# A change to a kernel

A Trainium2 kernel in raw Bass. Each change is traced through the code before it is run; then its result is given, and at the end why.

## The inputs

The reference program's inputs, by name, type and shape:

~~~text
L0_attn_x: float32 [1, 4096, 256]
L0_attn_ln_w: float32 [256]
L0_attn_ln_b: float32 [256]
L0_attn_W_in: float32 [256, 768]
L0_attn_conv_w: float32 [384, 3]
L0_attn_A: float32 [16, 16]
L0_attn_Bm: float32 [16, 384]
L0_attn_Cm: float32 [384, 16]
L0_attn_W_out: float32 [384, 256]
L0_ffn_sim_matrix: float32 [256, 16]
L0_ffn_gates: float32 [16]
L0_ffn_q_proj: float32 [16, 256, 128]
L0_ffn_k_proj: float32 [16, 256, 128]
L0_ffn_v_proj: float32 [16, 256, 128]
L0_ffn_o_proj: float32 [16, 128, 256]
L0_c: float32 [1, 256]
L0_wmod: float32 [256, 1536]
~~~

## The kernel

This version passes the check below. Parts that the changes do not touch are left out, as marked.

~~~python
from contextlib import ExitStack
import concourse.bass as bass
from concourse import mybir
F32 = mybir.dt.float32
F32R = mybir.dt.float32r
ALU = mybir.AluOpType
ACT = mybir.ActivationFunctionType
AX_X = mybir.AxisListType.X
def adaln_block_kernel(nc, x, ln_w, ln_b, w_in, conv_w, a_mat, a_mat_t, bm_t, cm_t, w_out,
                       sim, gates, q_proj, k_proj, v_proj, o_proj, cond, wmod, out):
    P = 128
    N, C = x.shape
    KC = C // P
    INNER = w_in.shape[1] // 2
    FI = INNER // P
    S = a_mat.shape[0]
    TAPS = conv_w.shape[1]
    E, _, H = q_proj.shape
    BT = 512
    TT = BT // P
    NB = N // BT
    NT = N // P
# ... lines 23 to 39 left out
    def wait(eng, sem, value):
        if not isinstance(value, int) or value > 0:
            eng.wait_ge(sem, value)
    class Link:
# ... lines 44 to 48 left out
        def done(self, ins):
            ins.then_inc(self.sem, 1)
            self.n += 1
        def wait(self):
            self.eng.wait_ge(self.sem, self.base + self.n)
# ... lines 54 to 66 left out
    with ExitStack() as whole:
# ... lines 68 to 71 left out
        def sem(name):
            return whole.enter_context(nc.semaphore(name))
        sb = alloc(whole)
        ident = sb("ident", [P, P])
        ones_f = sb("ones_f", [P, P])
        ones_r = sb("ones_r", [1, P], F32R)
        modv = sb("modv", [P, 6, C])
# ... lines 79 to 81 left out
        ps = whole.enter_context(nc.psum_tensor("ps", [P, 8, 512], F32))
# ... lines 83 to 101 left out
        xt = carve([TT, C])
        hb = carve([TT, C])
        sg = carve([FI, BT])
        n2 = carve([TT, C], at=2 * X2_COLS)
        ht = carve([KC, BT], at=3 * X2_COLS)
        h2 = carve([TT, C])
        x2 = carve([TT, C])
        gy = carve([FI, BT])
        h2t = carve([KC, BT])
        wmod_at = taken[0]
        data = carve([FI, BT + TAPS - 1])
        cv = carve([FI, BT])
        wmod_ld = carve([KC, 6 * C], at=wmod_at)
        win = carve([KC, 2 * INNER], at=5 * X2_COLS)
        cm_ld = carve([INNER], at=4 * X2_COLS)[0:3 * S]
        c_bc = carve([KC, P], at=4 * X2_COLS + INNER)
        simt = carve([KC, E], at=4 * X2_COLS + INNER + KC * P)
        powers_t = carve([2, P], at=4 * X2_COLS + INNER + KC * P + KC * E)
        w_third = carve([KC, 3, H], at=6 * X2_COLS + FI * BT)
        assert 2 * N <= taken[0]
        memory_r = sb("memory_r", [P, 4 * INNER * KC + 4 * KC * BT], F32R)
        WIN_COLS, XT_COLS = KC * 2 * INNER, KC * BT
        win_hi = memory_r[:, 0:WIN_COLS].rearrange("p (k n) -> p k n", k=KC)
        win_lo = memory_r[:, WIN_COLS:2 * WIN_COLS].rearrange("p (k n) -> p k n", k=KC)
        xt_parts = memory_r[:, 2 * WIN_COLS:].rearrange("p (q l k n) -> p q l k n", q=2, l=2, k=KC)
        xt_hi = [xt_parts[:, q, 0] for q in range(2)]
        xt_lo = [xt_parts[:, q, 1] for q in range(2)]
# ... lines 129 to 134 left out
        w_hi = sb("w_hi", [P, KC, E, 3, H], F32R)
        w_lo = sb("w_lo", [P, KC, E, 3, H], F32R)
        wst = sb("wst", [P, 2, KC, 3, H])
# ... lines 138 to 142 left out
        sn = sb("sn", [P, KC, E])
        sim_sq = sb("sim_sq", [P, KC, E])
        sig_gates = sb("sig_gates", [P, E])
        col_inv = sb("col_inv", [P, E])
        half_e = sb("half_e", [P, E])
        wout = sb("wout", [P, FI, C])
        cm_parts = sb("cm_parts", [3 * S, INNER], F32R)
        rank = sb("rank", [P, TT, E])
        c_col = sb("c_col", [P, KC])
        c_sig = sb("c_sig", [P, KC])
        lnw = sb("lnw", [P, KC])
        lnb = sb("lnb", [P, KC])
        cw = sb("cw", [P, FI, TAPS])
# ... lines 156 to 182 left out
        w_sum = sb("w_sum", [P, TT, 1])
        g_tmp = w_all[:].rearrange("p n e -> p (n e)").rearrange("p (g c) -> p g c", g=2)
        carriers = sem("carriers")
        params_in = sem("params_in")
        zeroed = sem("zeroed")
# ... lines 188 to 194 stand in the diff
        pool_const = sem("pool_const")
        sig_ready = sem("sig_ready")
        win_hi_ready = sem("win_hi_ready")
        cm_hi_ready = sem("cm_hi_ready")
        pre_dve = sem("pre_dve")
# ... lines 200 to 202 left out
        mod_mm = sem("mod_mm")
        mod_copied = sem("mod_copied")
        mod_ready = sem("mod_ready")
        parts_ready = sem("parts_ready")
        colnorm_mm = sem("colnorm_mm")
        col_ss = sem("col_ss")
        pow_mm = sem("pow_mm")
        pow_ready = sem("pow_ready")
# ... lines 211 to 216 left out
        ht_ready = sem("ht_ready")
        ht_lo_ready = sem("ht_lo_ready")
# ... lines 219 to 268 left out
        max_red = sem("max_red")
        h_scaled = sem("h_scaled")
        win_free = sem("win_free")
        STEPS = TT * E
        MOE_BANKS, QK_BANK = 4, 7
# ... lines 274 to 280 stand in the diff
        def w_arrived(eng, e):
            eng.wait_ge(w_in_sem[W_STAGE[e]], 16 * 3 * (W_STAGE[:e].count(W_STAGE[e]) + 1))
        MAX_FROM, MAX_EARLY = 6, TT * (KG - 1)
        SCAN_AT = {1 + 2 * k: k for k in range(SCAN)}
        PE_TRANSPOSE_N2, PE_Y, PE_OUT, PE_PROJECT, PE_TRANSPOSE_H2, PE_LOGITS, PE_BU = 19, 24, 27, 31, 40, 44, 49
# ... lines 286 to 294 left out
        def pw_m(k, shift=0):
            return powers[:, k, pad - S * shift:pad - S * shift + P]
        with nc.Block() as block:
            @block.sync
            def _(sp):
# ... lines 300 to 311 stand in the diff
                    (bmt[:], bm_t.rearrange("(f p) s -> p f s", p=P)),
                    (wout[:], w_out.rearrange("(f p) n -> p f n", p=P)),
                ] + cm_rows
                assert len(params) == N_PARAMS
# ... lines 316 to 318 left out
                for g in range(NB):
                    rows = slice(S * g, S * g + S)
# ... lines 321 to 391 left out
            def _(pool):
# ... lines 393 to 397 left out
                nc.gpsimd.memset(ones_f[:], 1.0).then_inc(pool_const, 1)
                pool.wait_ge(pool_const, 1)
                nc.gpsimd.affine_select(out=ident[:], in_=ones_f[:], compare_op=ALU.is_equal, fill=0.0, base=0,
# ... lines 401 to 405 left out
                def inv_std(i, p, n):
                    pool.wait_ge(mv_ready, upto(i, p, 2, n + 1))
                    link_a.done(nc.gpsimd.tensor_tensor(var_eps[:, n], mv[:, n, :, 1], eps[:], ALU.add))
# ... lines 409 to 414 left out
                def low_hidden(i, p):
                    pool.wait_ge(ht_ready, upto(i, p, 1, 1))
                    nc.gpsimd.tensor_tensor(xt_lo[1 - p], ht, xt_hi[1 - p].bitcast(F32), ALU.subtract
                                            ).then_inc(ht_lo_ready, 1)
                def second_norm(i, p):
                    link_b.block(i, p)
                    pool.wait_ge(mv2_ready, upto(i, p, 1, 1))
                    link_b.done(nc.gpsimd.tensor_tensor(var_eps[:, 2], mv[:, 2, :, 1], eps[:], ALU.add))
                    link_b.wait()
                    nc.gpsimd.tensor_tensor(rs[:, 2], var_eps[:, 2], minus_half[:], ALU.pow).then_inc(rs2_ready, 1)
                def residual(i, p):
                    pool.wait_ge(n2_ready, upto(i, p, 1, 1))
                    ga = modv[:, 2:3, :].to_broadcast([P, TT, C])
# ... lines 428 to 431 left out
                    nc.gpsimd.tensor_tensor(x2, xt, hb, ALU.add).then_inc(r_ready, 1)
# ... lines 433 to 435 left out
                def row_norms(i, p):
# ... lines 437 to 439 left out
                    link_b.done(nc.gpsimd.tensor_scalar(sumsq[:], sumsq[:], 1e-24, None, ALU.max))
# ... lines 441 to 444 left out
                    nc.gpsimd.tensor_tensor(xt_lo[p], h2t, xt_hi[p].bitcast(F32), ALU.subtract
                                            ).then_inc(xlo_ready, 1)
                first_norms(0, 0)
                pool.wait_ge(col_ss, 1)
                nc.gpsimd.tensor_tensor(col_inv[:], col_inv[:], half_e[:], ALU.pow).then_inc(col_inv_ready, 1)
                pool.wait_ge(win_free, 1)
# ... lines 451 to 468 left out
                    if ahead:
                        pieces(ahead, following(i, p), (i + 1, p))
                slots(pool, slot)
            @block.scalar
# ... lines 473 to 487 stand in the diff
                        nc.scalar.copy(w_hi[:, :, e], w_staged[W_STAGE[e]]).then_inc(w_hi_ready, 1)
                def hidden(i, p):
                    act.wait_ge(n2_transposed, upto(i, p, 1, 1))
                    wait(act, moe_mm, upto(i, p, STEPS, -2 * STEPS))
                    for k in range(KC):
                        nc.scalar.activation(ht[:, k], ps[:, X1 + k, :], ACT.Identity,
                                             bias=lnb[:, k:k + 1], scale=lnw[:, k:k + 1])
                        ins = nc.scalar.activation(xt_hi[1 - p][:, k], ps[:, X1 + k, :], ACT.Identity,
                                                   bias=lnb[:, k:k + 1], scale=lnw[:, k:k + 1])
                    ins.then_inc(ht_ready, 1)
                def data_out(i, p, first=False):
# ... lines 499 to 505 stand in the diff
                        nc.scalar.copy(data[:, :, 0:TAPS - 1], data[:, :, BT:BT + TAPS - 1]).then_inc(halo_ready, 1)
                        act.wait_ge(halo_ready, upto(i, p, 1, 0))
                    evacuate_projection(0, FI, i, p)
                def gates_out(i, p):
                    wait(act, out_mm, upto(i, p, 1, 0))
                    evacuate_projection(FI, 2 * FI, i, p)
                def evacuate_projection(f0, f1, i, p):
                    for f in range(f0, f1):
                        act.wait_ge(proj_mm, upto(i, p, 2 * FI, f + 1))
                        src = ps[:, X0 + (f + 2) % 3, :]
                        if f < FI:
                            nc.scalar.copy(data[:, f, TAPS - 1:], src)
                            nc.scalar.mul(cv[:, f], src, cw[:, f, TAPS - 1:TAPS]).then_inc(proj_evac, 1)
                        else:
                            nc.scalar.activation(gy[:, f - FI], src, ACT.Sigmoid).then_inc(proj_evac, 1)
                def conv_sigmoid(i, p):
                    act.wait_ge(conv_ready, upto(i, p, 1, 1))
                    wait(act, bu_mm, upto(i, p, 1, 0))
                    act.wait_ge(ht_lo_ready, upto(i, p, 1, 1))
                    nc.scalar.activation(sg, cv, ACT.Sigmoid).then_inc(csig_ready, 1)
                def bu_store(i, p):
                    act.wait_ge(bu_mm, upto(i, p, 1, 1))
                    wait(act, bu_out, upto(i, p, 16, 0))
                    nc.scalar.copy(bu[:], ps[0:S, X1, :]).then_inc(bu_ready, 1)
# ... lines 530 to 532 left out
                def row_squares(i, p):
# ... lines 534 to 536 left out
                    for t in range(TT):
                        ins = nc.scalar.activation(h2t[:, t // 2, (t % 2) * C:(t % 2 + 1) * C], h2[:, t], ACT.Square,
                                                   accum_out=sumsq[:, t:t + 1])
                    ins.then_inc(sumsq_ready, 1)
                def x_parts(i, p):
                    act.wait_ge(h2_transposed, upto(i, p, 1, 1))
                    act.wait_ge(sumsq_ready, upto(i, p, 1, 1))
                    src = ps[:, X1:X1 + 2, :]
                    nc.scalar.copy(h2t, src)
# ... lines 546 to 548 left out
                    nc.scalar.copy(xt_hi[p], src).then_inc(h2t_ready, 1)
# ... lines 550 to 552 left out
                def evacuate(i, p, t):
                    act.wait_ge(qk_mm, upto(i, p, TT, t + 1))
                    wait(act, qk_out[t % 2], upto(i, p, 16 * TT // 2, 16 * (t // 2)))
                    nc.scalar.copy(qk_st[:, t % 2], ps[:, QK_BANK, 0:2 * P].rearrange("p (a n) -> p a n", a=2)
                                   ).then_inc(qk_ready, 1)
                    act.wait_ge(qk_ready, upto(i, p, TT, t + 1))
                    cols = bass.ds(i * (2 * BT) + p * BT + t * P, P)
                    act.dma_start(qk_dram[:, :, cols], qk_st[:, t % 2]).then_inc(qk_out[t % 2], 16)
                    act.dma_start(v_dram[cols, :], acc[:, t % 2, 2 * H:]).then_inc(v_out[t % 2], 16)
                def last_tile(t):
                    tile, cols = NT - TT + t, slice(N - BT + t * P, N - BT + (t + 1) * P)
                    act.wait_ge(qk_mm, tile + 1)
                    act.wait_ge(qk_out[t % 2], 16 * (tile // 2))
                    nc.scalar.copy(v_all[:, tile], acc[:, t % 2, 2 * H:])
                    nc.scalar.copy(k_t[:, cols], ps[:, QK_BANK, P:2 * P])
                    ins = nc.scalar.copy(k_hi[:, cols], ps[:, QK_BANK, P:2 * P])
                    if t == TT - 1:
                        ins.then_inc(k_hi_ready, 1)
# ... lines 571 to 578 stand in the diff
                split_w(3, 6)
                bu_store(0, 0)
                def pieces(ahead, c, a, tile):
                    if ahead >= 2:
                        hidden(*a)
# ... lines 584 to 597 left out
                hidden(0, 1)
                split_w(6, 9)
                data_out(0, 1)
                split_w(9, 12)
                conv_sigmoid(0, 1)
                gates_out(0, 1)
                split_w(12, 14)
# ... lines 605 to 608 left out
                split_w(14, E)
                exp(0, 0)
                def slot(i, p, ahead):
                    if ahead:
                        pieces(ahead, following(i, p), (i + 1, p), lambda t: evacuate(i, p, t))
                    else:
                        act.wait_ge(q_in, 16)
                        act.wait_ge(moe_mm, (NB - 1) * STEPS)
                        nc.scalar.copy(q_hi[:, 0], q_st[:, 0]).then_inc(q_hi_ready, 1)
                        for t in range(TT):
                            for g in (2 * t, 2 * t + 1):
                                if g < NB - 1:
                                    act.wait_ge(kv_in[g], 32)
                                    nc.scalar.copy(k_hi[:, g * BT:(g + 1) * BT], k_t[:, g * BT:(g + 1) * BT]
# ... lines 623 to 632 left out
            def _(dve):
                link, more = Link(dve, dve_a, DVE_A), Link(dve, dve_b, DVE_B)
                taps = Link(dve, conv_link, TAPS - 2)
                tt, tr, ts = nc.vector.tensor_tensor, nc.vector.tensor_reduce, nc.vector.tensor_scalar
                def split_w(e0, e1):
                    for e in range(e0, e1):
                        dve.wait_ge(w_hi_ready, e + 1)
                        tt(w_lo[:, :, e], w_staged[W_STAGE[e]], w_hi[:, :, e].bitcast(F32), ALU.subtract
                           ).then_inc(w_lo_ready, 1)
                def stats(src, n, chain):
                    for t in range(TT):
                        ins = nc.vector.bn_stats(bst[:, n, t], src[:, t])
                    chain.done(ins)
# ... lines 646 to 650 left out
                def normalize(dst, src, n):
                    for t in range(TT):
                        ins = ts(dst[:, t], src[:, t], mv[:, n, t, 0:1], rs[:, n, t:t + 1], ALU.subtract, ALU.mult)
                    return ins
                def modulate(dst, src, n, first):
                    for t in range(TT):
                        ins = nc.vector.scalar_tensor_tensor(out=dst[:, t], in0=src[:, t], scalar=mv[:, n, t, 0:1],
                                                             in1=modv[:, first], op0=ALU.subtract, op1=ALU.mult)
                    return ins
                def shift(dst, n, second):
                    for t in range(TT):
                        ins = nc.vector.scalar_tensor_tensor(out=dst[:, t], in0=dst[:, t], scalar=rs[:, n, t:t + 1],
                                                             in1=modv[:, second], op0=ALU.mult, op1=ALU.add)
                    return ins
                def norm_piece(n, i, p):
                    if n == 0:
                        link.block(i, p)
                        dve.wait_ge(x_in, upto(i, p, 16, 16))
                        stats(xt, 0, link).then_inc(mv_ready, 1)
                    elif n == 1:
                        wait(dve, r_ready, upto(i, p, 1, 0))
                        dve.wait_ge(mv_ready, upto(i, p, 2, 1))
                        link.done(modulate(hb, xt, 0, 1))
                    elif n == 2:
                        link.wait()
                        dve.wait_ge(rs_ready, upto(i, p, 2, 1))
                        link.done(shift(hb, 0, 0))
                    elif n == 3:
                        link.wait()
                        stats(hb, 1, link).then_inc(mv_ready, 1)
                    else:
                        wait(dve, bu_mm, upto(i, p, 1, 0))
                        dve.wait_ge(rs_ready, upto(i, p, 2, 2))
                        normalize(n2, hb, 1).then_inc(n2_ready, 1)
                def conv_piece(j, i, p):
                    if j == 0:
                        taps.block(i, p)
                        dve.wait_ge(proj_evac, upto(i, p, 2 * FI, FI))
                    else:
                        taps.wait()
                    for f in range(FI):
                        ins = nc.vector.scalar_tensor_tensor(out=cv[:, f], in0=data[:, f, j:j + BT],
                                                             scalar=cw[:, f, j:j + 1], in1=cv[:, f],
                                                             op0=ALU.mult, op1=ALU.add)
                    if j < TAPS - 2:
                        taps.done(ins)
                    else:
                        ins.then_inc(conv_ready, 1)
# ... lines 699 to 716 left out
                def gate_times_y(i, p):
                    dve.wait_ge(y_mm, upto(i, p, 1, 1))
                    dve.wait_ge(proj_evac, upto(i, p, 2 * FI, 2 * FI))
                    tt(gy, gy, ps[:, X0:X0 + FI, :], ALU.mult).then_inc(gy_ready, 1)
# ... lines 721 to 723 left out
                def x2_piece(n, i, p):
                    if n == 0:
# ... lines 726 to 728 left out
                        tt(x2, x2, out_ps, ALU.add).then_inc(x2_ready, 1)
# ... lines 730 to 751 left out
                def route_piece(n, i, p):
                    link = more
                    if n == 0:
                        dve.wait_ge(logits_mm, upto(i, p, 1, 1))
                        dve.wait_ge(inv_norm_ready, upto(i, p, 1, 1))
                        op(tt(lg[:], ps[:, X0, 0:TT * E].rearrange("p (t e) -> p t e", e=E),
                              wide(inv_norm[:].rearrange("p (t a) -> p t a", a=1)), ALU.mult))
                        link.wait()
                        op(tt(lg[:], lg[:], wide(sig_gates[:].rearrange("p (a e) -> p a e", a=1)), ALU.subtract))
                    elif n == 1:
                        link.wait()
                        ts(gated[:], lg[:], 0.0, None, ALU.max)
                        ts(hard[:], lg[:], 0.0, None, ALU.is_gt)
# ... lines 765 to 767 left out
                    elif n == 2:
                        link.wait()
                        tt(shifted[:], gated[:], wide(g_max[:]), ALU.subtract).then_inc(shifted_ready, 1)
                        ts(inactive[:], g_max[:], 0.0, None, ALU.is_le)
                        op(tt(pick[:], lg[:], wide(top[:]), ALU.is_equal))
                        link.wait()
                        op(tt(pick[:], pick[:], rank[:], ALU.mult))
                    elif n == 3:
# ... lines 776 to 778 left out
                        op(tt(first_hot[:], rank[:], wide(top[:]), ALU.is_equal))
                    elif n == 4:
                        link.wait()
                        op(nc.vector.scalar_tensor_tensor(out=lg_rest[:], in0=first_hot[:], scalar=-1e30,
                                                          in1=lg[:], op0=ALU.mult, op1=ALU.add))
                        link.wait()
                        op(tr(top[:], lg_rest[:], AX_X, ALU.max))
                    elif n == 5:
                        link.wait()
                        op(tt(pick[:], lg_rest[:], wide(top[:]), ALU.is_equal))
                        link.wait()
                        op(tt(pick[:], pick[:], rank[:], ALU.mult))
                    elif n == 6:
# ... lines 792 to 794 left out
                        op(tt(pick[:], rank[:], wide(top[:]), ALU.is_equal))
                    elif n == 7:
                        link.wait()
                        op(tt(pick[:], pick[:], first_hot[:], ALU.add))
                        link.wait()
                        op(tt(pick[:], pick[:], wide(inactive[:]), ALU.mult))
                        link.wait()
                        op(tt(pick[:], pick[:], hard[:], ALU.add))
                    elif n == 8:
                        dve.wait_ge(exp_ready, upto(i, p, 1, 1))
                        link.wait()
                        op(tt(pick[:], pick[:], shifted[:], ALU.mult))
                        link.wait()
                        op(tr(w_sum[:], pick[:], AX_X, ALU.add))
                    elif n == 9:
# ... lines 810 to 812 left out
                        op(tt(w_cur[:, p], pick[:], wide(w_sum[:]), ALU.mult))
# ... lines 814 to 817 left out
                def piece(n, kind, c, a, ahead):
                    if kind == "norm" and ahead >= 2:
                        norm_piece(n, *a)
                    elif kind == "conv" and ahead >= 2:
                        conv_piece(n, *a)
# ... lines 823 to 830 left out
                def max_piece(n):
                    g, t = divmod(n, TT)
                    dve.wait_ge(max_mm, n + 1)
                    tr(mx[:, t, g:g + 1], ps[:, X0 + n % 2, :], AX_X, ALU.max).then_inc(max_red, 1)
                def pow_copy(k):
                    dve.wait_ge(pow_mm, k)
                    nc.vector.tensor_copy(powers[:, k, pad:], ps[:, QK_BANK, 0:P])
                    nc.vector.tensor_copy(powers_t[:, k % 2], ps[:, QK_BANK, P:2 * P]).then_inc(pow_ready, 1)
                pre = Link(dve, pre_dve, 0)
                norm_piece(0, 0, 0)
                dve.wait_ge(sig_ready, 1)
                pre.done(tt(c_sig[:], c_sig[:], c_col[:], ALU.mult))
                pre.wait()
# ... lines 844 to 877 stand in the diff
                pre.wait()
                for n, g in enumerate((2, 5)):
                    nc.vector.scalar_tensor_tensor(out=modv[:, g], in0=modv[:, g], scalar=-1.0,
                                                   in1=modv[:, g], op0=ALU.mult, op1=ALU.max)
                    ins = ts(g_tmp[:, n], g_tmp[:, n], -1.0, None, ALU.add)
                pre.done(ins)
                pre.wait()
                for n, g in enumerate((2, 5)):
# ... lines 886 to 901 stand in the diff
                   ).then_inc(parts_ready, 1)
# ... lines 903 to 909 stand in the diff
                    ins = tt(sn[:, k], simt[:, k], col_inv[:], ALU.mult)
                ins.then_inc(sn_ready, 1)
                for k in range(SCAN):
                    scan_step(k, 0, 0)
                    if k < 3:
                        split_w(3 + k, 4 + k)
                    elif SCAN - 4 <= k < SCAN - 1:
                        split_w(6 + k - (SCAN - 4), 7 + k - (SCAN - 4))
                state_parts(0, 0)
                gate_times_y(0, 0)
                for n in range(TAPS - 1):
                    conv_piece(n, 0, 1)
                split_w(9, 12)
                for n in range(X2_PIECES):
                    x2_piece(n, 0, 0)
                split_w(12, E)
                for n in range(ROUTE_PIECES):
                    route_piece(n, 0, 0)
                def slot(i, p, ahead):
                    c, a = following(i, p), (i + 1, p)
                    dve.wait_ge(w_ready, upto(i, p, 1, 1))
                    for s in range(STEPS):
# ... lines 932 to 934 left out
                        if e == 0:
# ... lines 936 to 940 left out
                            ts(dst, src, w, None, ALU.mult).then_inc(moe_acc, 1)
                        else:
                            dve.wait_ge(moe_acc, upto(i, p, STEPS, s))
                            nc.vector.scalar_tensor_tensor(out=dst, in0=src, scalar=w, in1=dst,
                                                           op0=ALU.mult, op1=ALU.add).then_inc(moe_acc, 1)
# ... lines 946 to 954 left out
                                route_piece(s - DVE_ROUTE, *c)
                        elif s >= MAX_FROM and (s - MAX_FROM) % 2 == 1 and (s - MAX_FROM) // 2 < MAX_EARLY:
                            max_piece((s - MAX_FROM) // 2)
                slots(dve, slot)
# ... lines 959 to 975 stand in the diff
                    nc.tensor.matmul(ps[:, QK_BANK, 0:P], mt, m, start=True, stop=True)
                    nc.tensor.matmul(ps[:, QK_BANK, P:2 * P], m, mt, start=True, stop=True).then_inc(pow_mm, 1)
                def n2_transposes(i, p):
                    pe.wait_ge(n2_ready, upto(i, p, 1, 1))
                    for k in range(KC):
                        for t in range(TT):
                            ins = nc.tensor.transpose(ps[:, X1 + k, t * P:(t + 1) * P],
                                                      n2[:, t, k * P:(k + 1) * P], ident[:])
                    ins.then_inc(n2_transposed, 1)
                def project(f, i, p, early=False):
                    if f == 0:
                        pe.wait_ge(ht_lo_ready, upto(i, p, 1, 1))
# ... lines 988 to 992 left out
                    cols = slice(f * P, (f + 1) * P)
                    for k in range(KC):
                        for n, (a, b) in enumerate(((win_hi, xt_hi), (win_hi, xt_lo), (win_lo, xt_hi))):
                            ins = nc.tensor.matmul(ps[:, X0 + (f + 2) % 3, :], a[:, k, cols], b[1 - p][:, k, :],
                                                   start=(k == 0 and n == 0), stop=(k == KC - 1 and n == 2))
                    ins.then_inc(proj_mm, 1)
                def input_term(i, p, first=False):
# ... lines 1000 to 1003 left out
                    for f in range(FI):
                        ins = nc.tensor.matmul(ps[0:S, X1, :], bmt[:, f, :], sg[:, f, :],
                                               start=(f == 0), stop=(f == FI - 1))
                    ins.then_inc(bu_mm, 1)
                def carry_piece(i, p):
                    pe.wait_ge(w_ready, upto(i, p, 1, 0))
                    pe.wait_ge(s_parts_ready, upto(i, p, 1, 0))
                    nc.tensor.matmul(ps[0:S, X0, P:P + 1], powers[:, 0, pad + P - S:pad + P],
                                     scan_s[SCAN % 2][:, GT - 1:GT], start=True, stop=True).then_inc(carry_mm, 1)
                def scan_piece(k, i, p, first=False):
# ... lines 1014 to 1020 left out
                    src, dst = scan_s[k % 2], ps[:, X0, (k % 2) * GT:(k % 2 + 1) * GT]
# ... lines 1022 to 1027 left out
                def y_piece(i, p, ahead):
                    pe.wait_ge(st_in, upto(i, p, 48, 48))
                    pe.wait_ge(bu_ready, upto(i, p, 1, 1))
                    if ahead >= 2:
                        pe.wait_ge(ht_ready, upto(i, p, 1, 2))
                    for f in range(FI):
                        ins = nc.tensor.matmul(ps[:, X0 + f, :], cm_parts[:, f * P:(f + 1) * P], st_parts[:],
                                               start=True, stop=True)
                    ins.then_inc(y_mm, 1)
                def out_piece(i, p):
                    pe.wait_ge(gy_ready, upto(i, p, 1, 1))
                    for t in range(TT):
                        dst = ps[:, X0 + t // 2, (t % 2) * C:(t % 2 + 1) * C]
# ... lines 1041 to 1044 left out
                def h2_transposes(i, p):
# ... lines 1046 to 1048 left out
                    for k in range(KC):
                        for t in range(TT):
                            ins = nc.tensor.transpose(ps[:, X1 + k, t * P:(t + 1) * P],
                                                      h2[:, t, k * P:(k + 1) * P], ident[:])
                    ins.then_inc(h2_transposed, 1)
                def logits_piece(i, p):
                    pe.wait_ge(h2t_ready, upto(i, p, 1, 1))
                    for t in range(TT):
                        for k in range(KC):
                            ins = nc.tensor.matmul(ps[:, X0, t * E:(t + 1) * E], h2t[:, k, t * P:(t + 1) * P],
                                                   sn[:, k, :], start=(k == 0), stop=(k == KC - 1))
                    ins.then_inc(logits_mm, 1)
                def qk_transposes(i, p, t):
                    pe.wait_ge(moe_acc, upto(i, p, STEPS, (t + 1) * E))
                    wait(pe, qk_ready, upto(i, p, TT, t))
                    nc.tensor.transpose(ps[:, QK_BANK, 0:P], acc[:, t % 2, 0:H], ident[:])
                    nc.tensor.transpose(ps[:, QK_BANK, P:2 * P], acc[:, t % 2, H:2 * H], ident[:]).then_inc(qk_mm, 1)
                def max_piece(n):
                    g, t = divmod(n, TT)
                    if n == 0:
                        pe.wait_ge(q_hi_ready, 1)
                    pe.wait_ge(k_hi_ready, g + 1)
                    if n >= 2:
# ... lines 1072 to 1093 stand in the diff
                    scan_piece(k, 0, 0, first=True)
                for f in range(FI):
                    project(f, 0, 1, early=True)
                pe.wait_ge(parts_ready, 1)
                pe.wait_ge(wout_ready, 1)
# ... lines 1099 to 1109 left out
                def slot(i, p, ahead):
                    c, a = following(i, p), (i + 1, p)
                    pe.wait_ge(xlo_ready, upto(i, p, 1, 1))
                    for s in range(STEPS):
                        t, e = divmod(s, E)
                        wait(pe, moe_acc, upto(i, p, STEPS, s - MOE_BANKS + 1))
                        rows = slice(t * P, (t + 1) * P)
                        for k in range(KC):
                            for n, (x_part, w_part) in enumerate(((xt_hi, w_hi), (xt_hi, w_lo), (xt_lo, w_hi))):
                                ins = nc.tensor.matmul(
                                    ps[:, s % MOE_BANKS, 0:H3], x_part[p][:, k, rows],
                                    w_part[:, k, e].rearrange("p t h -> p (t h)"),
                                    start=(k == 0 and n == 0), stop=(k == KC - 1 and n == 2))
# ... lines 1123 to 1158 left out
        o_hi = sb("o_hi", [P, E, C], F32R)
        o_lo = sb("o_lo", [P, E, C], F32R)
# ... lines 1161 to 1171 left out
        y = carve([2, C], at=2 * N + 4 * BT)
        yo = carve([2, C], at=2 * N + 4 * BT + 2 * C)
        x2b = sb("x2b", [P, TT, C])
# ... lines 1175 to 1240 left out
        with nc.Block() as block:
# ... lines 1242 to 1260 left out
            def _(pool):
                def finish_tile(i, p, t):
                    pool.wait_ge(y_acc, upto(i, p, TT * E, (t + 1) * E))
                    wait(pool, out_done[t % 2], upto(i, p, 16 * TT // 2, 16 * (t // 2)))
                    nc.gpsimd.tensor_tensor(yo[:, t % 2], y[:, t % 2], modv[:, 5], ALU.mult).then_inc(yo_scaled, 1)
# ... lines 1266 to 1268 left out
                    nc.gpsimd.tensor_tensor(yo[:, t % 2], yo[:, t % 2], x2b[:, t], ALU.add).then_inc(yo_ready, 1)
# ... lines 1270 to 1284 left out
                def finish():
                    done = 0
                    for j in range(NT):
# ... lines 1288 to 1293 left out
                        if j % PAIRS == ACT_PAIRS[0]:
                            wait(pool, tail_joined, t - 1)
                            nc.gpsimd.tensor_tensor(total, halves[0], halves[1], ALU.add).then_inc(tail_summed, 1)
                            done += 1
                        else:
                            for n in range(2):
                                pool.wait_ge(tail_summed, done)
                                nc.gpsimd.tensor_tensor(total, total, halves[n], ALU.add).then_inc(tail_summed, 1)
# ... lines 1302 to 1304 left out
            def _(act):
# ... lines 1306 to 1308 left out
                def split_q(i, p):
                    act.wait_ge(q_in, upto(i, p, 16, 16))
                    nc.scalar.copy(q_hi[:, p], q_st[:, p]).then_inc(q_hi_ready, 1)
                def split_v(g):
                    if g < NB - 1:
                        act.wait_ge(kv_in[g], 32)
                    nc.scalar.copy(v_hi[:, g * TT:(g + 1) * TT], v_all[:, g * TT:(g + 1) * TT]).then_inc(v_hi_ready, 1)
                def max_row(i, p):
                    act.wait_ge(neg_mm, upto(i, p, 1, 1))
                    nc.scalar.copy(neg_row[:, p], ps[0:1, NEG_BANK, :]).then_inc(neg_row_ready, 1)
# ... lines 1319 to 1326 left out
                def body(i, p, first, last):
                    more = not last and not (isinstance(i, int) and i == NB // 2 - 1)
                    for j in range(NT):
# ... lines 1330 to 1335 left out
                        if first and O_FROM <= j < O_FROM + E // 2:
                            pair = slice(2 * (j - O_FROM), 2 * (j - O_FROM) + 2)
                            nc.scalar.copy(o_hi[:, pair], o_stage[:, pair]).then_inc(o_hi_ready, 1)
# ... lines 1339 to 1353 left out
                    nc.scalar.copy(ot_hi[:, p], ps[:, O_BANK + p, :]).then_inc(ot_hi_ready, 1)
# ... lines 1355 to 1374 left out
            def _(dve):
# ... lines 1376 to 1412 left out
                def low_part(i, p, j):
                    dve.wait_ge(p_hi_ready, upto(i, p, NT, j + 1))
                    wait(dve, pv_mm, upto(i, p, NT, last_user(j)))
                    nc.vector.tensor_tensor(p_lo[:, j % PB], pf[:, j % PB], p_hi[:, j % PB].bitcast(F32),
                                            ALU.subtract).then_inc(p_lo_ready, 1)
                def accumulate(i, p, j):
                    t, pair = divmod(j, PAIRS)
                    dve.wait_ge(o_mm, upto(i, p, NT, j + 1))
                    for n in range(2):
# ... lines 1422 to 1426 left out
                        else:
                            dve.wait_ge(y_acc, upto(i, p, TT * E, t * E + e))
                            nc.vector.scalar_tensor_tensor(out=y[:, t % 2], in0=src, scalar=w, in1=y[:, t % 2],
                                                           op0=ALU.mult, op1=ALU.add).then_inc(y_acc, 1)
                def low_output(i, p):
                    dve.wait_ge(ot_hi_ready, upto(i, p, 1, 1))
                    nc.vector.tensor_tensor(ot_lo[:, p], ps[:, O_BANK + p, :], ot_hi[:, p].bitcast(F32),
                                            ALU.subtract).then_inc(ot_lo_ready, 1)
# ... lines 1435 to 1463 left out
                def finish():
# ... lines 1465 to 1468 left out
                    def join(t, chain):
# ... lines 1470 to 1475 left out
                        nc.vector.tensor_tensor(yo[:, t % 2], y[:, t % 2], modv[:, 5], ALU.mult).then_inc(yo_scaled, 1)
# ... lines 1477 to 1479 left out
                        nc.vector.tensor_tensor(yo[:, t % 2], yo[:, t % 2], x2b[:, t], ALU.add).then_inc(yo_ready, 1)
                    for j in range(NT):
# ... lines 1482 to 1485 left out
                        for n in range(2):
# ... lines 1487 to 1495 left out
                            else:
                                dve.wait_ge(tail_acc, chain)
                                nc.vector.scalar_tensor_tensor(out=y[:, t % 2], in0=src, scalar=w, in1=y[:, t % 2],
                                                               op0=ALU.mult, op1=ALU.add).then_inc(tail_acc, 1)
# ... lines 1500 to 1621 left out
~~~

## The check

Each version is built for the chip and then run in the instruction-level simulator with its race detector on. The run must end, and the outputs must be finite and agree with the reference within bounds. A version can fail by a data race, a semaphore race, a deadlock, NaN or inf, wrong values, a read of memory that it has not written, or a refusal by the build. The simulator fills memory that was never written with NaN and refuses most reads of bytes that still belong to an earlier tile.

## Change 1, to the kernel above

~~~diff
--- before.py
+++ after.py
@@ -188,7 +188,8 @@
         a_in = sem("a_in")
         x_in = sem("x_in")
         cond_in = sem("cond_in")
-        wmod_in = sem("wmod_in")
+        wmod_in = [sem(f"wmod_in{n}") for n in range(3)]
+        win_in = sem("win_in")
         w_in_sem = [sem(f"w_in{n}") for n in range(3)]
         w_hi_ready = sem("w_hi_ready")
         w_lo_ready = sem("w_lo_ready")
@@ -274,7 +275,7 @@
         X0, X1, X2 = 4, 5, 6
         DVE_A, DVE_B, POOL_A, POOL_B = 4, 23, 2, 2
         DVE_ROUTE = 46
-        N_PARAMS = 11
+        N_PARAMS = 10
         W_STAGE = [e % 3 if e < E - 4 else e % 2 for e in range(E)]
         def w_user(e):
             return max([n for n in range(e) if W_STAGE[n] == W_STAGE[e]] + [-1])
@@ -300,12 +301,16 @@
                 xv = tok_view(x)
                 sp.dma_start(c_col[:], cond).then_inc(cond_in, 16)
                 sp.dma_start(xt, xv[:, 0:TT, :]).then_inc(x_in, 16)
-                sp.dma_start(wmod_ld, wmod.rearrange("(k p) n -> p k n", p=P)).then_inc(wmod_in, 16)
+                for n in range(3):
+                    cols = slice(n * 2 * C, (n + 1) * 2 * C)
+                    sp.dma_start(wmod_ld[:, :, cols], wmod.rearrange("(k p) n -> p k n", p=P)[:, :, cols]
+                                 ).then_inc(wmod_in[n], 16)
+                    if n == 0:
+                        sp.dma_start(win, w_in.rearrange("(k p) n -> p k n", p=P)).then_inc(win_in, 16)
                 cm_rows = [(cm_ld[n * S:(n + 1) * S, :], cm_t) for n in range(3)]
                 params = [
                     (lnw[:], ln_w),
                     (lnb[:], ln_b),
-                    (win, w_in.rearrange("(k p) n -> p k n", p=P)),
                     (simt, sim.rearrange("(k p) e -> p k e", p=P)),
                     (sig_gates[:], gates.rearrange("(a e) -> a e", a=1).to_broadcast([P, E])),
                     (cw[:], conv_w.rearrange("(f p) j -> p f j", p=P)),
@@ -473,15 +478,16 @@
             def _(act):
                 act.wait_ge(cond_in, 16)
                 nc.scalar.activation(c_sig[:], c_col[:], ACT.Sigmoid).then_inc(sig_ready, 1)
+                act.wait_ge(win_in, 16)
+                nc.scalar.copy(win_hi, win).then_inc(win_hi_ready, 1)
+                act.wait_ge(mod_mm, 2)
+                nc.scalar.copy(modv[:, 3], ps[:, X1, C:2 * C])
+                nc.scalar.copy(modv[:, 2], ps[:, X1, 0:C]).then_inc(mod_copied, 1)
                 act.wait_ge(pool_const, 2)
                 nc.scalar.copy(ones_r[:], ones_f[0:1, :])
                 act.wait_ge(params_in, 16 * N_PARAMS)
                 nc.scalar.activation(sig_gates[:], sig_gates[:], ACT.Sigmoid)
-                nc.scalar.copy(win_hi, win).then_inc(win_hi_ready, 1)
                 nc.scalar.copy(cm_parts[:], cm_ld).then_inc(cm_hi_ready, 1)
-                act.wait_ge(mod_mm, 1)
-                nc.scalar.copy(modv[:, 3], ps[:, X1, C:2 * C])
-                nc.scalar.copy(modv[:, 2], ps[:, X1, 0:C]).then_inc(mod_copied, 1)
                 def split_w(e0, e1):
                     for e in range(e0, e1):
                         w_arrived(act, e)
@@ -499,7 +505,7 @@
                     wait(act, conv_ready, upto(i, p, 1, 0))
                     wait(act, u_ready, upto(i, p, 1, 0))
                     if first:
-                        act.wait_ge(mod_mm, 1)
+                        act.wait_ge(mod_mm, 3)
                         nc.scalar.mul(data[:, :, 0:TAPS - 1], ident[:, 0:FI * (TAPS - 1)].rearrange(
                             "p (f j) -> p f j", f=FI), 0.0)
                     else:
@@ -571,8 +577,8 @@
                     nc.scalar.copy(qk_st[:, t % 2, 0], ps[:, QK_BANK, 0:P]).then_inc(qk_ready, 1)
                     act.wait_ge(qk_ready, tile + 1)
                     act.dma_start(qk_dram[:, 0, cols], qk_st[:, t % 2, 0]).then_inc(qk_out[t % 2], 16)
+                hidden(0, 0)
                 split_w(0, 3)
-                hidden(0, 0)
                 data_out(0, 0, first=True)
                 gates_out(0, 0)
                 conv_sigmoid(0, 0)
@@ -844,34 +850,31 @@
                 for k in range(KC):
                     ins = nc.vector.tensor_copy(c_bc[:, k, :], c_sig[:, k:k + 1].to_broadcast([P, P]))
                 pre.done(ins)
+                dve.wait_ge(mod_mm, 1)
+                ts(modv[:, 1], ps[:, X0, C:2 * C], 1.0, None, ALU.add)
+                pre.done(nc.vector.tensor_copy(modv[:, 0], ps[:, X0, 0:C]))
+                pre.wait()
+                norm_piece(1, 0, 0)
+                norm_piece(2, 0, 0)
+                norm_piece(3, 0, 0)
+                dve.wait_ge(mod_mm, 3)
+                nc.vector.tensor_copy(modv[:, 5], ps[:, X2, C:2 * C])
+                ts(modv[:, 4], ps[:, X2, 0:C], 1.0, None, ALU.add)
+                dve.wait_ge(win_hi_ready, 1)
+                tt(win_lo, win, win_hi.bitcast(F32), ALU.subtract).then_inc(win_free, 1)
+                norm_piece(4, 0, 0)
                 dve.wait_ge(a_in, 16 * 2 * NB)
                 dve.wait_ge(pool_const, 2)
                 for blk in (powers[:, 0, pad:], powers_t[:, 0]):
                     ins = tt(blk, blk, ident[:], ALU.add)
                 ins.then_inc(pow_ready, 1)
+                dve.wait_ge(ht_ready, 1)
+                tt(xt_lo[1], ht, xt_hi[1].bitcast(F32), ALU.subtract).then_inc(ht_lo_ready, 1)
+                pow_copy(1)
                 dve.wait_ge(params_in, 16 * N_PARAMS)
                 pre.done(tt(sim_sq[:], simt, simt, ALU.mult))
-                dve.wait_ge(mod_mm, 1)
-                ts(modv[:, 1], ps[:, X0, C:2 * C], 1.0, None, ALU.add)
-                nc.vector.tensor_copy(modv[:, 0], ps[:, X0, 0:C])
-                nc.vector.tensor_copy(modv[:, 5], ps[:, X2, C:2 * C])
-                pre.done(ts(modv[:, 4], ps[:, X2, 0:C], 1.0, None, ALU.add))
+                dve.wait_ge(mod_copied, 1)
                 pre.wait()
-                norm_piece(1, 0, 0)
-                dve.wait_ge(colnorm_mm, 1)
-                ts(col_inv[:], ps[:, QK_BANK, 0:E], 1e-24, None, ALU.max).then_inc(col_ss, 1)
-                norm_piece(2, 0, 0)
-                pow_copy(1)
-                norm_piece(3, 0, 0)
-                pow_copy(2)
-                dve.wait_ge(win_hi_ready, 1)
-                tt(win_lo, win, win_hi.bitcast(F32), ALU.subtract).then_inc(win_free, 1)
-                norm_piece(4, 0, 0)
-                for k in range(3, 5):
-                    pow_copy(k)
-                dve.wait_ge(ht_ready, 1)
-                tt(xt_lo[1], ht, xt_hi[1].bitcast(F32), ALU.subtract).then_inc(ht_lo_ready, 1)
-                dve.wait_ge(mod_copied, 1)
                 for n, g in enumerate((2, 5)):
                     ins = ts(g_tmp[:, n], modv[:, g], 0.0, 2.0, ALU.is_ge, ALU.mult)
                 pre.done(ins)
@@ -886,16 +889,21 @@
                     ins = nc.vector.scalar_tensor_tensor(out=modv[:, g], in0=modv[:, g], scalar=0.25,
                                                          in1=g_tmp[:, n], op0=ALU.max, op1=ALU.mult)
                 ins.then_inc(mod_ready, 1)
-                split_w(0, 3)
-                for n in range(TAPS - 1):
-                    conv_piece(n, 0, 0)
+                for k in range(2, 5):
+                    pow_copy(k)
+                    split_w(k - 2, k - 1)
                 pow_copy(5)
+                conv_piece(0, 0, 0)
+                pow_copy(6)
+                conv_piece(1, 0, 0)
+                pow_copy(7)
+                dve.wait_ge(colnorm_mm, 1)
+                ts(col_inv[:], ps[:, QK_BANK, 2 * P:2 * P + E], 1e-24, None, ALU.max).then_inc(col_ss, 1)
                 norm_piece(0, 0, 1)
                 dve.wait_ge(csig_ready, 1)
                 tt(sg, sg, cv, ALU.mult).then_inc(u_ready, 1)
                 for n in range(1, 4):
                     norm_piece(n, 0, 1)
-                pow_copy(6)
                 dve.wait_ge(cm_hi_ready, 1)
                 third = slice(2 * S, 3 * S)
                 tt(cm_parts[third, :], cm_ld[third, :], cm_parts[third, :].bitcast(F32), ALU.subtract
@@ -903,7 +911,6 @@
                 dve.wait_ge(mod_ready, 1)
                 tt(wout[:], wout[:], modv[:, 2:3, :].to_broadcast([P, FI, C]), ALU.mult).then_inc(wout_ready, 1)
                 norm_piece(4, 0, 1)
-                pow_copy(7)
                 pow_copy(8)
                 dve.wait_ge(col_inv_ready, 1)
                 for k in range(KC):
@@ -959,17 +966,19 @@
             @block.tensor
             def _(pe):
                 pe.wait_ge(pre_dve, 2)
-                pe.wait_ge(wmod_in, 16)
-                for b in range(3):
+                for n in range(3):
+                    pe.wait_ge(wmod_in[n], 16)
                     for k in range(KC):
-                        ins = nc.tensor.matmul(ps[:, X0 + b, :], c_bc[:, k, :], wmod_ld[:, k, b * BT:(b + 1) * BT],
+                        ins = nc.tensor.matmul(ps[:, X0 + n, :], c_bc[:, k, :], wmod_ld[:, k, n * BT:(n + 1) * BT],
                                                start=(k == 0), stop=(k == KC - 1))
-                ins.then_inc(mod_mm, 1)
-                pe.wait_ge(pre_dve, 3)
-                for k in range(KC):
-                    ins = nc.tensor.matmul(ps[:, QK_BANK, 0:E], ones_f[:], sim_sq[:, k, :],
-                                           start=(k == 0), stop=(k == KC - 1))
-                ins.then_inc(colnorm_mm, 1)
+                    ins.then_inc(mod_mm, 1)
+                def column_norms():
+                    pe.wait_ge(pre_dve, 4)
+                    pe.wait_ge(pow_ready, 8)
+                    for k in range(KC):
+                        ins = nc.tensor.matmul(ps[:, QK_BANK, 2 * P:2 * P + E], ones_f[:], sim_sq[:, k, :],
+                                               start=(k == 0), stop=(k == KC - 1))
+                    ins.then_inc(colnorm_mm, 1)
                 def next_power(k):
                     pe.wait_ge(pow_ready, k)
                     m, mt = powers[:, k - 1, pad:], powers_t[:, (k - 1) % 2]
@@ -1072,22 +1081,18 @@
                         pe.wait_ge(max_red, n - 1)
                     nc.tensor.matmul(ps[:, X0 + n % 2, :], q_hi[:, 0, t * P:(t + 1) * P], k_hi[:, g * BT:(g + 1) * BT],
                                      start=True, stop=True).then_inc(max_mm, 1)
-                pe.wait_ge(col_ss, 1)
-                for k in range(1, 3):
-                    next_power(k)
                 pe.wait_ge(mod_copied, 1)
                 n2_transposes(0, 0)
-                for k in range(3, 5):
-                    next_power(k)
+                next_power(1)
                 pe.wait_ge(win_free, 1)
                 for f in range(2 * FI):
                     project(f, 0, 0)
-                next_power(5)
+                    next_power(2 + f)
+                column_norms()
                 input_term(0, 0)
-                next_power(6)
-                next_power(7)
                 pe.wait_ge(bu_ready, 1)
                 n2_transposes(0, 1)
+                pe.wait_ge(col_ss, 1)
                 next_power(8)
                 pe.wait_ge(pow_ready, SCAN)
                 for k in range(SCAN):
~~~

### Trace

**Step 1. Hunks in order.**
- Semaphores: `wmod_in` becomes a list of three, and `win_in` is added.
- `N_PARAMS` goes 11 to 10.
- SP: `wmod_ld` arrives in three column thirds. `win` leaves `params` and is loaded after the first third.
- ACT prologue: `win_hi` moves ahead of the parameter wait, and `modv[:, 3]`/`modv[:, 2]` are copied at `mod_mm` 2.
- `data_out`, first call: waits `mod_mm` 3.
- ACT: `hidden(0, 0)` moves ahead of `split_w(0, 3)`.
- DVE prologue: norm pieces, `win_lo`, powers, `sim_sq` and column norms are reordered. Column norms read QK_BANK (7) at `2 * P:2 * P + E`.
- DVE: `pow_copy` 2 to 7 is interleaved with `split_w` and two `conv_piece` calls; two old `pow_copy` lines go.
- PE: one `mod_mm` per bank, `column_norms()` becomes a function, and `next_power` is spread through the projections.

**Step 2. Shapes and aliases.** The old slices `b * BT` over `6 * C` with three trips give C = 256, KC = 2, TT = 4. If `X2_COLS` is TT*C = 1024 and `carve(at=...)` advances the cursor, FI = 3 gives: `sg` at 2048, `n2` and `ht` at 2048 and 3072, `h2` at 4096, `x2` at 5120, `gy` at 6144, `h2t` at 7680. Then `w_third` (6*1024 + 1536 = 7680) starts exactly where `h2t` does. The carve body is left out, so these offsets are an inference. FI = 3 agrees with `ps[:, X0:X0 + FI, :]` stopping below bank 7.

**Step 3. DMA counts.** Does any wait see the wrong total? `params` loses exactly the `win` entry, so `assert len(params) == N_PARAMS` and `16 * N_PARAMS` = 160 agree. Each `wmod_in[n]` counts one DMA to 16, as does `win_in`. The Trainium skill's DMA page warns that two transfers in flight on one semaphore can fill each other's count; here each has its own. Third n covers columns 512n to 512n+511, which is what PE reads at `n * BT`.

**Step 4. Modulation banks.** PE fills X0, X1, X2 (4, 5, 6), and `mod_mm` reaches 1, 2, 3. DVE reads bank 4 at `mod_mm` 1 while PE writes 5 or 6. ACT reads bank 5 at 2 while PE writes 6. DVE reads bank 6 at 3. The PSUM page calls a shared bank and quadrant the collision; these banks differ. Could later PE writes meet those reads? `n2_transposes(0, 0)` writes bank 5 after `pe.wait_ge(mod_copied, 1)`. `project(0)` writes bank 6 and `project(1)` bank 4 after `win_free`, whose increment follows both DVE copies in program order. No collision is left.

**Step 5. `pre` counts.** Dones are `c_sig` 1, `c_bc` 2, `modv[:, 0]` 3, `sim_sq` 4. PE waits 2 for `c_bc` and 4 for `sim_sq`. The `pre.wait()` at 3 precedes `norm_piece(1, 0, 0)`, which reads `modv[:, 1]`. The one after `dve.wait_ge(mod_copied, 1)` stands at 4, later than the write of `modv[:, 5]`, so `g_tmp` reads finished values.

**Step 6. Is `ident` ready for the early transpose?** PE formerly passed `pre_dve` 3 and `col_ss` first, after DVE's `pool_const` wait. Now neither `mod_copied` nor DVE's path to `n2_ready` waits `pool_const` 2. However, `norm_piece(4, 0, 0)` waits `rs_ready` 2, which Pool raises in `first_norms(0, 0)`, issued after `affine_select`. The GPSIMD page warns that consecutive Pool instructions are no barrier between cores. It also states that completion needs all eight cores done and that each core starts N+1 after finishing its share of N. The completion of the later `rs` instruction therefore lies behind every core's share of `ident`. This is the thinnest order in the change, but it is present. `ones_f` in `column_norms` is covered directly: DVE waits `pool_const` 2 before `sim_sq`.

**Step 7. Up to the first projection.** DVE issues `win_lo` after `win_hi_ready`, then `n2_ready`, then `pow_ready` 1, then waits `ht_ready`. ACT needs `win_in`, `mod_mm` 2, `pool_const` 2, parameters, then `n2_transposed` in `hidden`. PE needs `mod_copied` and `n2_ready`. None of these needs `ht_ready`, so DVE proceeds to `ht_lo_ready`. PE's `next_power(1)` needs `pow_ready` 1, issued before DVE's wait. `lnw` and `lnb` are covered by the parameter wait ahead of `hidden`.

**Step 8. Power chain.** `pow_copy(k)` raises `pow_ready` to k+1.
- f = 0: `next_power(2)` needs 2, met by `pow_copy(1)`.
- f = 1: `next_power(3)` needs 3, from `pow_copy(2)`, which DVE reaches after `mod_ready`.
- f = 3: `next_power(5)` needs 5, from `pow_copy(4)`. Between those copies DVE runs `split_w` 0, 1, 2, each needing ACT's `w_hi_ready`. ACT does all three right after `hidden(0, 0)` and before `data_out`.
- f = 5: `next_power(7)` needs 7, from `pow_copy(6)`.

With FI = 3 the loop covers 2 to 7, and 8 follows later, so each power occurs once. Bank reuse at f = 3 to 5 needs evacuations f = 0 to 2, all from `data_out(0, 0, first=True)`, which does not wait for the conv on its first block. `powers_t` alternates: `pow_copy(k)` writes slot k%2 after matmul k, which read the other slot. No circular wait appears.

**Step 9. Convolution.** `conv_piece(0, 0, 0)` and `conv_piece(1, 0, 0)` replace a loop of TAPS-1. If TAPS were 4, `j < TAPS - 2` would hold at j = 1, `conv_ready` would stay 0, and `conv_sigmoid` would hang DVE at `csig_ready`. With TAPS = 3, j = 1 raises `conv_ready`. The printed line `TAPS = conv_w.shape[1]`, with `L0_attn_conv_w` of [384, 3], gives TAPS = 3. The matching literal unrolling of the powers, exact for FI = 3, suggests that the literals fit the shapes, so this is not a finding.

**Step 10. Column norms in bank 7.** `column_norms` waits `pow_ready` 8, that is `pow_copy(7)` done. DVE then waits `colnorm_mm`, reads columns 256 onward and raises `col_ss`. `next_power(8)` waits `col_ss`, so its write cannot meet that read. The matmul's start flag clears only written-bits, and the next pair starts afresh.

Pool waits `col_ss` before `col_inv`, `win_free` and what follows. Could DVE need that later Pool work before raising `col_ss`? Between `norm_piece(4, 0, 0)` and `col_ss` DVE waits only on PE, ACT, DMA and its own links. DVE itself first waits on `r_ready` in `norm_piece(1, 0, 1)`, after `col_ss`. `col_inv_ready` is also later. No cycle.

**Step 11. Reused bytes.** `data` and `cv` overlie `wmod_ld`; `act.wait_ge(mod_mm, 3)` now covers the last third. `x2` and `gy` overlie `win`: Pool waits `win_free`, and gate projections follow PE's own `win_free` wait. `sg` overlies `n2` and `ht`; `conv_sigmoid` waits `ht_lo_ready`, while `hidden` waited `n2_transposed`. The SP lines after the parameters are left out, but ACT formerly needed the first three expert weights before `hidden(0, 0)`, so their arrival cannot depend on it.

**Step 12. Forecast.** No printed line gives a fault. The riskiest new access is PE's read of `ident` in `n2_transposes(0, 0)`, closed by `dve.wait_ge(rs_ready, upto(i, p, 2, 2))` ahead of `n2_ready`. The leading alternative is a race over `ident`. The version is expected to pass.

Verdict before the run: it passes the check (chance of passing: 80 in 100).

### Result

The version passed the check.

## Why change 1 passed

A near version failed with a data race:

~~~text
PsumBankConflict: PSUM bank conflict (core 0): DVE READ(ps) and the earlier PE WRITE(ps) both use PSUM bank 7, partitions 0-31, and nothing orders them: the earlier instruction is PE instruction #66 and engine DVE is only synchronized with PE instructions through #64.
Prior Instruction I-5941 :  PE Matmult out=[dt.float32@ps_set+3840:[[4096, 128], [1, 16]]] in=[dt.float32@sim_sq_set+16:[[32, 128], [1, 16]], dt.float32@ones_f_set:[[128, 128], [1, 128]]] start_tensor_calc=False stop_tensor_calc=True tile_size=(128, 128) tile_position=(0, 0)  update:S[colnorm_mm]++1
[cut]
~~~

From that version to this one:

~~~diff
--- before.py
+++ after.py
@@ -975,4 +975,5 @@
                 def column_norms():
                     pe.wait_ge(pre_dve, 4)
+                    pe.wait_ge(pow_ready, 8)
                     for k in range(KC):
                         ins = nc.tensor.matmul(ps[:, QK_BANK, 2 * P:2 * P + E], ones_f[:], sim_sq[:, k, :],
@@ -1092,4 +1093,5 @@
                 pe.wait_ge(bu_ready, 1)
                 n2_transposes(0, 1)
+                pe.wait_ge(col_ss, 1)
                 next_power(8)
                 pe.wait_ge(pow_ready, SCAN)
~~~

The weakest place is the column-norm product sharing bank 7 with the powers. Its output `ps[:, QK_BANK, 2 * P:2 * P + E]` and the columns read by `pow_copy(7)`, `ps[:, QK_BANK, 0:2 * P]` in all, are disjoint. The message nevertheless faults the bank, and the PSUM page says that disjoint columns of one bank and quadrant still collide.

The line that keeps it right is `pe.wait_ge(pow_ready, 8)`. `pow_ready` stands at 1 before `pow_copy(1)`, and `pow_copy(k)` raises it to k+1, so 8 means that `pow_copy(7)` has finished reading.

The near version lacked that line, and `column_norms` waited only for `pre_dve`. The message names the matmul on `sim_sq` that updates `colnorm_mm`, PE #66, with DVE synchronized only through #64. With KC = 2, TT = 4 and FI = 3, and counting from 1, PE issues 6 modulation matmuls, 8 transposes, 2 for `next_power(1)` and 6 × (6 + 2) more, so #64 ends `next_power(7)`. The DVE instruction is cut, but it is likely a copy of `pow_copy(7)`, which has waited exactly that far. The rule comes from the message and the PSUM page; the order comes from the code.

On a chip. No chip run of this version is shown, and a pass in the simulator leaves that open.

The trace in hindsight. The forecast was right. Step 10 decided it, by tying `pow_ready` 8 to `pow_copy(7)`; step 12 ranked `ident` as riskier. Step 4, "`n2_transposes(0, 0)` writes bank 5", is incomplete: it writes 5 and 6, and `n2_ready` protects DVE's reads of 6. Step 8, "Between those copies DVE runs `split_w` 0, 1, 2", is false: expert 2 follows `pow_copy(4)`. Step 10, "DVE waits only on PE, ACT, DMA and its own links", is false: DVE also waits `pool_const` 2, which Pool raises earlier. Step 2 lacked the carve body and step 6 the body of `first_norms`; no race on `ident` was reported. The count to #64 supports FI = 3.

To carry over. When a matmul is moved into a PSUM bank that another engine is still evacuating, check for a wait on the last evacuation before it, even if the columns are disjoint.
